# A change to a kernel

A Trainium2 kernel in raw Bass. Each change is traced through the code before it is run; then its result is given, and at the end why.

## The inputs

The reference program's inputs, by name, type and shape:

~~~text
x: float32 [2, 512, 256]
ctx_1024: float32 [2, 1024, 256]
mask_1x1xSxS2_ik0: int32 [1, 1, 512, 1024]
mask_BxSxS2_bk0: bool [2, 512, 1024]
L0_xattn_Wq: float32 [256, 256]
L0_xattn_bq: float32 [256]
L0_xattn_Wk: float32 [256, 256]
L0_xattn_bk: float32 [256]
L0_xattn_Wv: float32 [256, 256]
L0_xattn_bv: float32 [256]
L0_xattn_Wo: float32 [256, 256]
L0_xattn_bo: float32 [256]
L0_ffn_w_red: float32 [256, 16]
L0_ffn_wg: float32 [8, 16]
L0_ffn_W1: float32 [8, 256, 512]
L0_ffn_b1: float32 [8, 512]
L0_ffn_W2: float32 [8, 512, 256]
L0_ffn_b2: float32 [8, 256]
L1_xattn_Wq: float32 [256, 256]
L1_xattn_Wk: float32 [256, 256]
L1_xattn_Wv: float32 [256, 256]
L1_xattn_gq: float32 [256]
L1_xattn_bq: float32 [256]
L1_xattn_gk: float32 [256]
L1_xattn_bk: float32 [256]
L1_xattn_gv: float32 [256]
L1_xattn_bv: float32 [256]
L1_ffn_sg: float32 [704, 256]
L1_ffn_su: float32 [704, 256]
L1_ffn_sd: float32 [256, 704]
L1_ffn_rg: float32 [7, 704, 256]
L1_ffn_ru: float32 [7, 704, 256]
L1_ffn_rd: float32 [7, 256, 704]
L1_ffn_wr: float32 [7, 256]
L1_ffn_rb: float32 [7]
~~~

## The kernel

This version passes the check below. Parts that the changes do not touch are left out, as marked.

~~~python
from contextlib import ExitStack
import concourse.bass as bass
from concourse import mybir
F32 = mybir.dt.float32
BF16 = mybir.dt.bfloat16
I32 = mybir.dt.int32
U32 = mybir.dt.uint32
U8 = mybir.dt.uint8
ALU = mybir.AluOpType
ACT = mybir.ActivationFunctionType
AX = mybir.AxisListType.X
D = 256
H = 16
HD = 16
NB = 2
S = 512
SK = 1024
FK = 256
NT = NB * S // 128
VW = HD + 1
VT = H * VW + 16
E0, F0 = 8, 512
E1, F1 = 7, 704
# ... lines 24 to 30 left out
SLOT = 2 * 2 * F1 + NJ1 * D
# ... lines 32 to 35 left out
MAGIC = float(0x5F3759DF)
CONSTS = 14
class Steps:
    def __init__(self, sem, n=0):
        self.sem, self.n = sem, n
    def up(self):
        self.n += 1
        return self.sem, 1
    def now(self):
        return self.sem, self.n
def build(nc, A, out):
# ... lines 47 to 49 left out
    def sem(name):
        if name not in made:
            made[name] = ctx.enter_context(nc.semaphore(name))
        return made[name]
    def sb(name, shape, dt):
        return ctx.enter_context(nc.sbuf_tensor(name, shape, dt))
    X = sb("X", [128, NT, D], F32)
    XT = sb("XT", [128, 2, NT * 128], F32)
# ... lines 58 to 62 left out
    BC = sb("BC", [128, 2, D], F32)
# ... lines 64 to 66 left out
    VR = sb("VR", [128, 8 * VT], F32)
    VV = VR[:, :].rearrange("p (t v) -> p t v", v=VT)
# ... lines 69 to 77 left out
    W = sb("W", [128, 8 * SLOT], F32)
    a0 = 4 * SLOT
    QT = W[:, a0:a0 + 4096].rearrange("p (g n) -> p g n", g=NG)
    KT = W[:, a0 + 4096:a0 + 6144].rearrange("p (g n) -> p g n", g=NG)
# ... lines 82 to 88 stand in the diff
    OB = W[:, a0 + 12288:a0 + 14336].rearrange("p (i q c) -> p i q c", i=2, c=D)
    OS = W[:, a0 + 16384:a0 + 17408].rearrange("p (i n) -> p i n", i=2)
    KTg = W[:, a0:a0 + 2048].rearrange("p (k n) -> p k n", k=2)
    QTg = W[:, a0 + 2048:a0 + 3072].rearrange("p (k n) -> p k n", k=2)
# ... lines 93 to 95 left out
    NRg = W[:, a0 + 7168:a0 + 8192].rearrange("p (t c) -> p t c", c=D)
    MIg = W[:, a0 + 8192:a0 + 9216].bitcast(I32)
    MUg = W[:, a0 + 8192:a0 + 8448].bitcast(U8)
    m0i = W[:, 0:4096].bitcast(I32).rearrange("p (q n) -> p q n", q=4)
# ... lines 100 to 106 stand in the diff
        mt.append(W[:, o + 512:o + 768])
    bsf = W[0:8, a0 + 14336:a0 + 15104]
    bsp = W[0:8, a0 + 15104:a0 + 16256].bitcast(BF16).rearrange("p (s n) -> p s n", s=3)
    Y2 = XT[:, :, :].rearrange("p k n -> p (k n)").rearrange("p (t c) -> p t c", c=D)
    ident = sb("ident", [128, 128], F32)
# ... lines 112 to 118 left out
    MV = sb("MV", [128, 16, 2], F32)
    ST = sb("ST", [128, 16, 6], F32)
    NW = sb("NW", [128, 5, 16], F32)
# ... lines 122 to 144 left out
    tei = sb("tei", [128, TILES1 + 1], I32)
    posf = sb("posf", [128, 2, NT], F32)
# ... lines 147 to 159 stand in the diff
    ys = nc.dram_tensor("scratch_y", [TILES1 * 128, D], F32).ap()
    x_v = A["x"].rearrange("(t p) c -> p t c", p=128)
# ... lines 162 to 170 left out
    LAYER0 = {"rows_dve": 4, "rows_act": 4, "rowsT_0": 2, "rowsT_1": 2, "rows_turned": 4, "logits_ps": 1, "logits": 1, "lg": 1,
# ... lines 172 to 178 stand in the diff
    STATS = {"x0_0": 1, "x0_1": 2, "rows0_0": 3, "rows0_1": 4, "keys1": 5, "vals1": 6, "x1_0": 7, "x1_1": 8, "q1_0": 9, "q1_1": 10,
             "rows1_0": 11, "rows1_1": 12}
    def at(l, name, n):
        return sem(name), l * LAYER0[name] + n
    def turn4(bank, rows, k):
        for t in range(4):
            m = pe.transpose(PS[:, bank, t * 128:(t + 1) * 128], rows[t][:, k * 128:(k + 1) * 128], ident[:, :])
        return m
# ... lines 187 to 199 left out
    def heads(rows):
        return rows.rearrange("p (h v) -> p h v", v=32)[:, :, 0:HD]
    def by_head(row):
        return row.rearrange("p (h d) -> p h d", d=HD)
    def half(bank, j):
        return PS[:, bank, (j % 2) * 256:(j % 2 + 1) * 256]
    def projected(bank, j, wi, src, c):
        for k in range(2):
            m = pe.matmul(half(bank, j), src[:, k, c:c + 128], WP[:, wi, k, :], start=(k == 0), stop=(k == 1))
        return m
    own = Steps(sem("dve_own"))
# ... lines 211 to 227 stand in the diff
            if come[i]:
                dve.wait_ge(*come[i])
            dve.bn_stats(ST[:, c0 + i, :], srcs[i]).then_inc(*v.up())
        dve.wait_ge(*v.now())
# ... lines 232 to 239 stand in the diff
        return act.activation(dst, src, ACT.Identity, bias=NW[:, 4, i:i + 1], scale=NW[:, 2, i:i + 1])
# ... lines 241 to 244 left out
    def load_rows(l):
        for i, n in enumerate(["bv", "bo"] if l == 0 else ["gv", "bv"]):
            sp.dma_start(BC[:, i, :], row_bc(A[f"L{l}_xattn_{n}"])).then_inc(sem("bc"), 16)
# ... lines 248 to 250 left out
                     A["L0_ffn_W1"][e].rearrange("(k p) n -> p k n", p=128)).then_inc(sem(f"w_{e}"), 16)
# ... lines 252 to 256 left out
        up = W[:, o:o + 4 * F1].rearrange("p (k w n) -> p k w n", k=2, w=2)
# ... lines 258 to 296 left out
        dve.scalar_tensor_tensor(kt, val, cols[:, 10, 0:1], kt, ALU.mult, ALU.add).then_inc(sem("masked"), 1)
# ... lines 298 to 312 left out
    def pool_start():
# ... lines 314 to 327 left out
        for dst, pattern, by in ((iota_e, [[1, 8]], 0), (iota_j, [[128, 8]], 0), (iota_t, [[1, TILES1]], 0), (rowe, [[0, 1]], 1)):
# ... lines 329 to 335 stand in the diff
            pool.tensor_tensor(bsf, bsf, bsp[:, s, :], ALU.subtract).then_inc(sem("bias_parts"), 1)
# ... lines 337 to 341 left out
        pool.dma_start(BS[:, :], bd.rearrange("s e n -> (s e) n")).then_inc(sem("bs"), 16)
# ... lines 343 to 352 stand in the diff
        act.wait_ge(sem("stats"), STATS["x0_0"])
        for i in (2, 3):
            normal_act(i, XN[:, i, :], X[:, i, :]).then_inc(sem("xn_act"), 1)
# ... lines 356 to 359 left out
        act.activation(XT[:, 0, 0:512], PS[:, 6, :], ACT.Copy).then_inc(sem("xt_0"), 1)
        for g in range(2, 4):
            keys_out(0, g, g)
        act.wait_ge(sem("stats"), STATS["x0_1"])
        for i in (6, 7):
            normal_act(i, XN[:, i, :], X[:, i, :]).then_inc(sem("xn_act"), 1)
# ... lines 366 to 380 left out
    def queries_out(l, b, g, bank):
        act.wait_ge(*at(l, "q_ps", 4 * b + g + 1))
        act.activation(QT[:, g, 512 * b:512 * b + 512], PS[:, bank, :], ACT.Identity, bias=cb[:, (0, 3)[l], g:g + 1],
                       scale=cols[:, 0, g:g + 1] if l == 0 else cb[:, 2, g:g + 1]).then_inc(sem("qt"), 1)
    def pe_start():
# ... lines 386 to 397 left out
        def queries(b, g):
# ... lines 399 to 404 left out
            projected_heads(bank, 1, g, XT[:, :, 512 * b:512 * b + 512]).then_inc(sem("q_ps"), 1)
# ... lines 406 to 409 left out
        keys(3)
# ... lines 411 to 416 stand in the diff
            if j % 2:
# ... lines 418 to 422 left out
        pe.wait_ge(*at(0, "qt", 4))
# ... lines 424 to 431 stand in the diff
        dve.tensor_tensor(cb[:, 0, :], cols[:, 4, :], cols[:, 0, :], ALU.mult).then_inc(*v.up())
# ... lines 433 to 438 left out
        dve.wait_ge(*v.now())
        dve.tensor_tensor(cb[:, 1, :], cb[:, 1, :], cols[:, 3, :], ALU.add).then_inc(sem("col_bias"), 1)
        settle(v, dve.memset(VR[:, 0:4 * VT], 1.0))
        for b in range(NB):
            tiles = range(4 * b, 4 * b + 4)
            statistics(v, [X[:, t, :] for t in tiles], [(sem(f"x{b}"), 16)] * 4, 4 * b).then_inc(sem("stats"), 1)
            dve.wait_ge(sem("stats"), STATS[f"x0_{b}"])
            for i in (4 * b, 4 * b + 1):
# ... lines 447 to 453 stand in the diff
                              half(4 + j // 2, j).rearrange("p (h d) -> p h d", d=HD),
                              BC[:, 0, :].rearrange("p (h d) -> p h d", d=HD), ALU.add).then_inc(sem("vals"), 1)
        dve.wait_ge(*at(0, "turned", 4))
        dve.tensor_copy(XT[:, 1, 512:1024], PS[:, 7, :]).then_inc(sem("xt_1"), 1)
# ... lines 458 to 460 left out
        for _ in range(2):
            settle(v, dve.tensor_scalar(junk[0:24, :], rowe[:, :], 8.0, -8.0, ALU.is_ge, ALU.mult))
            settle(v, dve.tensor_tensor(rowe[:, :], rowe[:, :], junk[0:24, :], ALU.add))
        dve.tensor_reduce(hm[:, :], ident[:, :].rearrange("p (h d) -> p h d", d=HD), AX, ALU.add).then_inc(*v.up())
        key_counts_dve(v, 0, 0, 4)
        dve.tensor_scalar(mval0, mc[0][:, 0, :], 0.0, -1.0e30, ALU.is_equal, ALU.mult).then_inc(*v.up())
# ... lines 467 to 487 stand in the diff
            b, g, u = s // 4, s % 4, 8 * s + i
            j, r = i % 4, 32 * (i % 4)
# ... lines 490 to 495 stand in the diff
                c = 512 * b + 128 * (2 * (i // 4) + q)
                m = pe.matmul(PS[:, u % 3, q * FK:(q + 1) * FK], QT[r:r + 32, g, c:c + 128],
                              KT[r:r + 32, g, b * FK:(b + 1) * FK], start=True, stop=True)
            m.then_inc(sem("m_full"), 1)
        def turn_max(s):
            nonlocal uses7
# ... lines 502 to 507 stand in the diff
            uses7 += 1
        def weights(s, i):
            b, g, u = s // 4, s % 4, 8 * s + i
            kb, r = i // 4, 32 * (i % 4)
            if i == 0:
                pe.wait_ge(*at(l, "free7", uses7))
            if u >= 3:
                pe.wait_ge(*at(l, "e_free", u - 2))
            pe.matmul(PS[:, 3 + u % 3, :], KT[r:r + 32, g, b * FK + kb * 128:b * FK + (kb + 1) * 128],
                      QT[r:r + 32, g, 512 * b:512 * (b + 1)], start=True, stop=True).then_inc(sem("e_full"), 1)
        def outputs(s):
            nonlocal uses6
            b, g = s // 4, s % 4
            if uses6:
                pe.wait_ge(*at(l, "free6", uses6))
            pe.wait_ge(*at(l, "e_free", 8 * s + 8))
            for kb in range(2):
                for j in range(4):
                    h = 4 * g + j
                    m = pe.matmul(PS[32 * j:32 * j + 32, 6, :], VV[:, 2 * b + kb, h * VW:h * VW + 32], PX[s % 2][:, 4 * kb + j, :],
                                  start=(kb == 0), stop=(kb == 1), skip_group_check=True)
            m.then_inc(sem("full6"), 1)
            uses6 += 1
            assert uses6 == out_use(l, s)
        def turn_out(s):
            nonlocal uses7
            pe.wait_ge(*at(l, "free6", uses6))
            pe.wait_ge(*at(l, "free7", uses7))
            for q in range(4):
                m = pe.transpose(PS[:, 7, q * 128:(q + 1) * 128], OS[:, s % 2, q * 128:(q + 1) * 128], ident[:, :])
            m.then_inc(sem("full7"), 1)
# ... lines 539 to 567 stand in the diff
            pe.wait_ge(*at(1, "qt", 4))
# ... lines 569 to 571 left out
        for s in range(8):
            more = s < 7
            if more:
# ... lines 575 to 598 stand in the diff
                scores(s + 1, 6)
# ... lines 600 to 620 stand in the diff
        front_turn(l, 1)
        front_logits(l, 1)
    def dve_attend(l, v):
        uses7 = 0
        def top(s, i):
            u = 8 * s + i
            dve.wait_ge(*at(l, "m_full", u + 1))
            q, c = 2 * (i // 4), 32 * (i % 4) + ROW_MAX
            dve.tensor_reduce(NM[:, s % 2, q:q + 2, c], PS[:, u % 3, :].rearrange("p (q n) -> p q n", q=2), AX, ALU.max
                              ).then_inc(sem("m_free"), 1)
        def add_max(s):
# ... lines 632 to 634 left out
            qt = QT[:, s % 4, 512 * (s // 4):512 * (s // 4) + 512]
            dve.tensor_tensor(qt, qt, PS[:, 7, :], ALU.add).then_inc(sem("free7"), 1)
        def divide(s):
            nonlocal uses7
            b, g = s // 4, s % 4
            uses7 += 1
            dve.wait_ge(*at(l, "full7", uses7))
            o = PS[:, 7, :].rearrange("p (q j v) -> p q j v", q=4, v=32)
            settle(v, dve.reciprocal(rlf[:, :, :], o[:, :, :, HD]))
# ... lines 644 to 650 stand in the diff
        def close_turn(b):
            nonlocal uses7
            uses7 += 1
# ... lines 654 to 708 stand in the diff
        else:
            close(1)
        front_rows(l, v, 1)
        front_take(l, 1)
    def act_attend(l):
        def weights(s, i):
            u = 8 * s + i
            act.wait_ge(*at(l, "e_full", u + 1))
            if s >= 2 and i == 0:
                act.wait_ge(*at(l, "full6", out_use(l, s - 2)))
# ... lines 719 to 767 stand in the diff
            pe.wait_ge(*at(1, "xn_act", 2 * b + 2))
            for k in range(2):
                if b:
                    pe.wait_ge(*at(1, f"xt_{k}", 1))
                turn4(6 + k, [XN[:, 4 * b + j, :] for j in range(4)], k).then_inc(sem("turned"), 1)
# ... lines 773 to 784 left out
        pe.wait_ge(sem("q1_rows"), 4)
# ... lines 786 to 792 left out
            statistics(v, [X[:, t, :] for t in tiles], [None] * 4, 4 * b).then_inc(sem("stats"), 1)
            dve.wait_ge(sem("stats"), STATS[f"x1_{b}"])
            for i in (4 * b, 4 * b + 1):
                normal_dve(i, XN[:, i, :], X[:, i, :]).then_inc(sem("xn_dve"), 1)
# ... lines 797 to 810 left out
                   ).then_inc(sem("stats"), 1)
        dve.wait_ge(sem("stats"), STATS["q1_0"])
        for j in range(2):
            normal_dve(8 + j, heads(RB[0][:, j, :]), by_head(half(4, j))).then_inc(sem("q1_rows"), 1)
        dve.wait_ge(*at(1, "turned", 4))
        dve.tensor_copy(XT[:, 1, 512:1024], PS[:, 7, :]).then_inc(sem("xt_1"), 1)
    def act_queries1():
        def x_rows(b):
            act.wait_ge(sem("stats"), STATS[f"x1_{b}"])
            for i in (4 * b + 2, 4 * b + 3):
                normal_act(i, XN[:, i, :], X[:, i, :]).then_inc(sem("xn_act"), 1)
        x_rows(0)
        act.wait_ge(*at(1, "turned", 1))
        act.activation(XT[:, 0, 0:512], PS[:, 6, :], ACT.Copy).then_inc(sem("xt_0"), 1)
        x_rows(1)
        act.wait_ge(sem("stats"), STATS["q1_0"])
        for j in range(2, 4):
# ... lines 828 to 833 stand in the diff
                           ).then_inc(sem("q1_raw"), 1)
# ... lines 835 to 851 stand in the diff
    def pe_general(l):
        asked, answered = sem(f"g{l}_asked"), sem(f"g{l}_answered")
        turns = 0
        def turn():
            nonlocal turns
            if turns:
                pe.wait_ge(answered, turns)
            turns += 1
        def outputs(h):
            for kb in range(8):
                m = pe.matmul(PS[:, 4, h * VW:(h + 1) * VW], PTg[:, kb * 128:(kb + 1) * 128], VV[:, kb, h * VW:(h + 1) * VW],
                              start=(kb == 0), stop=(kb == 7))
            return m
# ... lines 865 to 868 left out
        for b in range(NB):
# ... lines 870 to 891 left out
            for qb in range(4):
# ... lines 893 to 908 left out
                if l == 0:
                    c0 = (4 * b + qb) * 128
# ... lines 911 to 917 left out
    def dve_general(l, v):
        asked, answered = sem(f"g{l}_asked"), sem(f"g{l}_answered")
# ... lines 920 to 926 left out
        def normal_rows(gamma):
            statistics(v, [half(2 + j // 2, j) for j in range(4)], [None] * 4).then_inc(*v.up())
            dve.wait_ge(*v.now())
# ... lines 930 to 933 left out
            return m
# ... lines 935 to 941 stand in the diff
            dve.wait_ge(sem("vv1"), 4)
        dve.wait_ge(*at(l, "bc", 32))
# ... lines 944 to 947 left out
        bc = [BC[:, i, :].rearrange("p (h d) -> p h d", d=HD) for i in range(2)]
        for b in range(NB):
# ... lines 950 to 990 left out
            for qb in range(4):
# ... lines 992 to 1013 left out
                if l == 1:
                    dve.tensor_tensor(x, x, ob, ALU.add).then_inc(*v.up())
                    masked_keys(0).then_inc(answered, 1)
                    continue
                masked_keys(0).then_inc(answered, 1)
                turn()
# ... lines 1020 to 1027 stand in the diff
            dve.wait_ge(sem("stats"), STATS["q1_1"])
        if l == 0:
            for i, name in enumerate(LAYER0_FAST):
                dve.memset(ST[:, i, 0:1], 0.0).then_inc(sem(name), LAYER0_FAST[name])
                dve.wait_ge(sem(name), LAYER0_FAST[name])
        dve.wait_ge(*v.now())
# ... lines 1034 to 1041 left out
    def sp_general(l):
# ... lines 1043 to 1049 left out
        for b in range(NB):
# ... lines 1051 to 1054 left out
            for qb in range(4):
# ... lines 1056 to 1058 left out
                else:
                    sp.dma_start(MUg, A["mask1"][b, qb * 128:(qb + 1) * 128, :]).then_inc(sem(f"g{l}_mask"), 16)
# ... lines 1061 to 1065 left out
    def front_turn(l, b):
        pe.wait_ge(*at(l, "rows_dve", 2 * b + 2))
        pe.wait_ge(*at(l, "rows_act", 2 * b + 2))
# ... lines 1069 to 1093 stand in the diff
        tiles = range(4 * b, 4 * b + 4)
        statistics(v, [X[:, t, :] for t in tiles], [None] * 4, 4 * b).then_inc(sem("stats"), 1)
        dve.wait_ge(sem("stats"), STATS[f"rows{l}_{b}"])
        for i in (4 * b, 4 * b + 1):
# ... lines 1098 to 1109 stand in the diff
        if l == 0:
            dve.tensor_copy(lg, ps).then_inc(sem("logits"), 1)
        else:
# ... lines 1113 to 1118 stand in the diff
        for i in (4 * b + 2, 4 * b + 3):
# ... lines 1120 to 1126 stand in the diff
        def pe_any():
            pe_general(l)
# ... lines 1129 to 1131 left out
        def dve_any():
            v = Steps(sem(f"dve_a{l}"))
            dve_general(l, v)
            for b in range(NB):
                dve.wait_ge(*v.now())
                front_rows(l, v, b)
                front_take(l, b)
        def act_any():
            act_general(l)
# ... lines 1141 to 1150 stand in the diff
        r2 = R2[:, :, 0:n]
        settle(v, dve.tensor_tensor(r2, P, bb(top, n), ALU.not_equal))
        settle(v, dve.scalar_tensor_tensor(r2, r2, 100.0, iota_e[:, 0:n].unsqueeze(1).to_broadcast([128, NT, n]), ALU.mult, ALU.add))
# ... lines 1154 to 1174 left out
    def routes(v, l, n, choices, oh_all, counts):
# ... lines 1176 to 1207 left out
        total, way, more = ends[:, n - 1:n], ne[:, 1, 0:1], ne[:, 1, 1:2]
# ... lines 1209 to 1231 left out
    def act_ffn0():
# ... lines 1233 to 1235 left out
        act.activation(mu1, m1i, ACT.Copy).then_inc(sem("mu"), 1)
        act.wait_ge(sem("pads"), 1)
        act.wait_ge(sem("stats"), STATS["keys1"])
        for j in range(2, 4):
            normal_act(j, heads(RB[0][:, j, :]), by_head(half(3, j))).then_inc(sem("nk_rows"), 1)
        act.wait_ge(sem("stats"), STATS["vals1"])
        for j in range(2, 4):
            normal_act(4 + j, NV[:, j, :], half(5, j)).then_inc(sem("nv_rows"), 1)
    def pool_ffn0():
# ... lines 1245 to 1250 stand in the diff
        pe.wait_ge(sem("wp_0"), 16)
        for j in range(4):
            m = projected(2 + j // 2, j, 0, CTf, KCOLS[j])
# ... lines 1254 to 1263 left out
        for _ in softmax_rows(v, 0, E0):
            pass
        for _ in first_max(v, R1[:, :, 0:E0], E0, oh, gw[:, 0, :], rs[:, 4, :]):
            pass
        for _ in routes(v, 0, E0, [oh], oh, COUNTS0):
# ... lines 1269 to 1273 left out
                   ).then_inc(sem("stats"), 1)
        dve.wait_ge(sem("pads"), 1)
        dve.wait_ge(sem("stats"), STATS["keys1"])
# ... lines 1277 to 1279 left out
                   ).then_inc(sem("stats"), 1)
        dve.wait_ge(sem("stats"), STATS["vals1"])
        for j in range(2):
            normal_dve(4 + j, NV[:, j, :], half(4, j)).then_inc(sem("nv_rows"), 1)
# ... lines 1284 to 1296 left out
            def up(i):
                bk = i % 2
                pe.wait_ge(sem("xs_ready"), i + 1)
                if i < E0:
                    pe.wait_ge(*at(0, f"w_{i}", 32))
                if i > 1:
                    pe.wait_ge(sem("gelu"), i - 1)
                pe.matmul(PS[:, bk, :], OHE[0:24, i, :], BS[:, 0:F0], start=True, stop=False)
                for k in range(2):
                    m = pe.matmul(PS[:, bk, :], XS[:, i % 2, k, :], W[:, bass.ds(hold[i] * EXP0 + k * F0, F0)],
                                  start=False, stop=(k == 1))
                m.then_inc(sem("up"), 1)
# ... lines 1309 to 1327 left out
                        pe.wait_ge(sem("nv_rows"), 4)
# ... lines 1329 to 1341 left out
            pe.wait_ge(sem("bs"), 16)
# ... lines 1343 to 1357 left out
                act.wait_ge(sem("up"), i + 1)
# ... lines 1359 to 1376 left out
                    dve.wait_ge(sem("up"), i - 1)
# ... lines 1378 to 1550 left out
        for _ in steps:
# ... lines 1552 to 1713 left out
def laid_out(i, np):
# ... lines 1715 to 1721 left out
    for n in ("Wq", "Wk", "Wv", "Wo"):
        a[f"L0_xattn_{n}T"] = c(i[f"L0_xattn_{n}"].T)
    for n in ("Wq", "Wk"):
# ... lines 1725 to 1735 stand in the diff
        a[n + "T"] = c(i["L1_ffn_" + n].transpose(0, 2, 1))
# ... lines 1737 to 1750 left out
~~~

## The check

Each version is built for the chip and then run in the instruction-level simulator with its race detector on. The run must end, and the outputs must be finite and agree with the reference within bounds. A version can fail by a data race, a semaphore race, a deadlock, NaN or inf, wrong values, a read of memory that it has not written, or a refusal by the build. The simulator fills memory that was never written with NaN and refuses most reads of bytes that still belong to an earlier tile.

## Change 1, to the kernel above

~~~diff
--- before.py
+++ after.py
@@ -82,7 +82,7 @@
     PX = [PR[:, :].rearrange("p (i n) -> p i n", i=8), W[:, a0 + 6144:a0 + 10240].rearrange("p (i n) -> p i n", i=8)]
     NM = W[:, a0 + 10240:a0 + 11264].rearrange("p (i q n) -> p i q n", i=2, q=4)
     RB = [W[:, o:o + 2048].rearrange("p (t c) -> p t c", c=32 * H) for o in (a0 + 7168, a0 + 14336)]
-    RW = W[:, a0 + 16384:a0 + 17408].rearrange("p (t c) -> p t c", c=D)
+    RW = W[:, a0 + 11264:a0 + 12288].rearrange("p (t c) -> p t c", c=D)
     WH = W[:, 7168:9216].rearrange("p (i k n) -> p i k n", i=2, k=2)
     NV = W[:, a0 + 11264:a0 + 12288].rearrange("p (t c) -> p t c", c=D)
     mval0 = W[:, a0 + 11264:a0 + 11520]
@@ -100,7 +100,6 @@
     mu0 = W[:, 4096:6144].bitcast(BF16).rearrange("p (q n) -> p q n", q=4)
     mu1 = W[:, a0:a0 + 4096].bitcast(BF16).rearrange("p (q n) -> p q n", q=8)
     m1i = W[:, a0 + 14336:a0 + 16384].bitcast(U8).rearrange("p (q n) -> p q n", q=8)
-    xrT = W[0:16, a0 + 11264:a0 + 12288]
     mc, mt = [], []
     for o in (6144, a0 + 6144):
         mc.append(W[:, o:o + 512].rearrange("p (q n) -> p q n", q=2))
@@ -147,13 +146,14 @@
     posi = sb("posi", [128, 2, NT], I32)
     gw = sb("gw", [128, 2, NT], F32)
     rs = sb("rs", [128, 6, NT], F32)
-    wred = sb("wred", [128, 2, 16], F32)
+    wrT = sb("wrT", [16, D], F32)
+    ones16 = sb("ones16", [16, 128], F32)
+    WGC = sb("WGC", [128, 2, 8], F32)
     wr = sb("wr", [128, 2, E1], F32)
     rbb = sb("rbb", [128, E1], F32)
-    wg = sb("wg", [8, 16], F32)
-    wgs = sb("wgs", [8, 8], F32)
-    wgn = sb("wgn", [8, 16], F32)
     wgT = sb("wgT", [16, 8], F32)
+    wgq = sb("wgq", [16, 8], F32)
+    wgs = sb("wgs", [128, 3, 8], F32)
     PS = ctx.enter_context(nc.psum_tensor("PS", [128, 8, 512], F32))
     bd = nc.dram_tensor("scratch_bias", [3, 8, 768], BF16).ap()
     xs = nc.dram_tensor("scratch_x", [TILES1 * 128, D], F32).ap()
@@ -172,7 +172,7 @@
               "ex": 1, "onehot": 1, "ranks": 1, "counts": 1, "pos": 1, "tiles": 1, "scattered": 16 * NT, "flag": 1, "count": 1,
               "counted": 1, "bc": 32, "wp_1": 16, "wp_3": 16, "xt_0": 2, "xt_1": 2, "turned": 4,
               "xn_dve": 4, "xn_act": 4, "m": 16, "mu": 1, "kt": 4, "qt": 8, "q_ps": 8, "k_ps": 4}
-    LAYER0_FAST = {"masked": 4, "m_full": 64, "m_free": 64, "e_full": 64, "e_free": 64, "full6": 12, "free6": 12, "full7": 20, "free7": 20}
+    LAYER0_FAST = {"masked": 4, "m_full": 64, "m_free": 64, "e_full": 64, "e_free": 64, "full6": 10, "free6": 10, "full7": 18, "free7": 18}
     LAYER0.update(LAYER0_FAST)
     LAYER0.update({f"w_{e}": 32 for e in range(8)})
     LAYER0.update({f"got_{t}": 16 for t in range(NT)})
@@ -211,17 +211,17 @@
     def settle(v, ins):
         ins.then_inc(*v.up())
         dve.wait_ge(*v.now())
-    def inverse_root(v, c0, n):
+    def inverse_root_steps(v, c0, n):
         var = MV[:, c0:c0 + n, 1]
         a, b, y, t = (NW[:, i, c0:c0 + n] for i in range(4))
         dve.tensor_scalar(a, var, EPS, -0.5, ALU.add, ALU.mult).then_inc(*v.up())
         settle(v, dve.tensor_scalar(b, var, EPS, None, ALU.add))
         settle(v, dve.tensor_scalar(y.bitcast(I32), b.bitcast(I32), -0.5, MAGIC, ALU.mult, ALU.add))
         for _ in range(3):
+            yield
             settle(v, dve.tensor_tensor(t, y, y, ALU.mult))
             settle(v, dve.tensor_tensor(t, t, a, ALU.mult))
             settle(v, dve.scalar_tensor_tensor(y, t, 1.5, y, ALU.add, ALU.mult))
-        return y
     def statistics(v, srcs, come, c0=0):
         n = len(srcs)
         for i in range(n):
@@ -232,8 +232,9 @@
         for i in range(n):
             dve.bn_aggr(MV[:, c0 + i, :], ST[:, c0 + i, :]).then_inc(*v.up())
         dve.wait_ge(*v.now())
-        y = inverse_root(v, c0, n)
-        return dve.scalar_tensor_tensor(NW[:, 4, c0:c0 + n], MV[:, c0:c0 + n, 0], -1.0, y, ALU.mult, ALU.mult)
+        for _ in inverse_root_steps(v, c0, n):
+            pass
+        return dve.scalar_tensor_tensor(NW[:, 4, c0:c0 + n], MV[:, c0:c0 + n, 0], -1.0, NW[:, 2, c0:c0 + n], ALU.mult, ALU.mult)
     def normal_dve(i, dst, src):
         return dve.tensor_scalar(dst, src, MV[:, i, 0:1], NW[:, 2, i:i + 1], ALU.subtract, ALU.mult)
     def normal_act(i, dst, src):
@@ -329,7 +330,7 @@
             pool.iota(dst[:, :], pattern=pattern, base=0, channel_multiplier=by,
                       allow_small_or_imprecise_dtypes=True).then_inc(c, 1)
         pool.memset(NM[:, :, :, :], 0.0).then_inc(c, 1)
-        pool.wait_ge(sem("small"), 48)
+        pool.wait_ge(sem("small"), 32)
         pool.tensor_copy(bsp[:, 0, :], bsf).then_inc(sem("bias_parts"), 1)
         for s in range(2):
             pool.wait_ge(sem("bias_parts"), 2 * s + 1)
@@ -343,10 +344,10 @@
     def act_start():
         act.dma_start(cols[:, :, :], A["cols"]).then_inc(sem("col"), 16)
         load_keys0()
-        act.dma_start(wg[:, :], A["L0_ffn_wg"]).then_inc(sem("small"), 16)
+        act.dma_start(wgT[:, :], A["L0_ffn_wgT"]).then_inc(sem("small2"), 16)
         act.dma_start(bsf[:, 0:F0], A["L0_ffn_b1"]).then_inc(sem("small"), 16)
         act.dma_start(bsf[:, F0:F0 + D], A["L0_ffn_b2"]).then_inc(sem("small"), 16)
-        act.dma_start(wred[:, :, :], A["L0_ffn_w_red"].rearrange("(k p) g -> p k g", p=128)).then_inc(sem("small2"), 16)
+        act.dma_start(wrT[:, :], A["L0_ffn_w_redT"]).then_inc(sem("small2"), 16)
         act.dma_start(wr[:, :, :], A["L1_ffn_wrT"].rearrange("(k p) g -> p k g", p=128),
                       allow_slow_non_contiguous=True).then_inc(sem("small2"), 16)
         act.dma_start(rbb[:, :], row_bc(A["L1_ffn_rb"])).then_inc(sem("small2"), 16)
@@ -411,6 +412,11 @@
         pe.wait_ge(sem("wh1"), 16)
         for g in range(NG):
             queries(0, g)
+        pe.wait_ge(sem("wg_sq"), 1)
+        pe.wait_ge(*at(0, "qt", 3))
+        for k in range(2):
+            pe.matmul(PS[:, 2, k * 8:(k + 1) * 8], wrT[:, k * 128:(k + 1) * 128], wgT[:, :], start=True, stop=True)
+        pe.matmul(PS[:, 2, 16:24], ones16[:, :], wgq[:, :], start=True, stop=True).then_inc(sem("wg_ps"), 1)
         pe.wait_ge(*at(0, "wp_1", 16))
         for j in range(4):
             m = projected(4 + j // 2, j, 1, CTf, KCOLS[j])
@@ -424,8 +430,6 @@
         pe.wait_ge(*at(0, "counted", 1))
         for g in range(NG):
             queries(1, g)
-        pe.wait_ge(sem("wg_dve"), 1)
-        pe.transpose(PS[0:16, 7, 0:8], wgn[:, :], ident[0:8, 0:8]).then_inc(sem("wgT_turned"), 1)
     def dve_start():
         v = own
         dve.wait_ge(sem("col"), 16)
@@ -447,7 +451,26 @@
                 normal_dve(i, XN[:, i, :], X[:, i, :]).then_inc(sem("xn_dve"), 1)
         dve.wait_ge(*at(0, "turned", 2))
         dve.tensor_copy(XT[:, 1, 0:512], PS[:, 7, :]).then_inc(sem("xt_1"), 1)
+        dve.memset(ones16[:, :], 1.0).then_inc(*v.up())
+        dve.wait_ge(*v.now())
+        dve.wait_ge(sem("small2"), 64)
+        dve.tensor_tensor(wgq[:, :], wgT[:, :], wgT[:, :], ALU.mult).then_inc(sem("wg_sq"), 1)
         dve.wait_ge(*at(0, "bc", 32))
+        dve.wait_ge(*at(0, "xn_act", 4))
+        dve.wait_ge(*at(0, "xn_dve", 4))
+        dve.tensor_tensor(X[:, :, :], X[:, :, :], BC[:, 1, :].unsqueeze(1).to_broadcast([128, NT, D]), ALU.add
+                          ).then_inc(sem("x_bo"), 1)
+        dve.wait_ge(sem("wg_ps"), 1)
+        y, t, a = (wgs[:, i, :] for i in range(3))
+        settle(v, dve.tensor_scalar(a, PS[:, 2, 16:24], 1e-8, None, ALU.max))
+        settle(v, dve.tensor_scalar(y.bitcast(I32), a.bitcast(I32), -0.5, MAGIC, ALU.mult, ALU.add))
+        for _ in range(4):
+            settle(v, dve.tensor_tensor(t, y, y, ALU.mult))
+            settle(v, dve.tensor_tensor(t, t, a, ALU.mult))
+            settle(v, dve.tensor_scalar(t, t, -0.5, 1.5, ALU.mult, ALU.add))
+            settle(v, dve.tensor_tensor(y, y, t, ALU.mult))
+        dve.tensor_tensor(WGC[:, :, :], PS[:, 2, 0:16].rearrange("p (k e) -> p k e", k=2),
+                          y.unsqueeze(1).to_broadcast([128, 2, 8]), ALU.mult).then_inc(sem("wgc"), 1)
         for j in range(4):
             dve.wait_ge(sem("vals_ps"), j // 2 + 1)
             dve.tensor_tensor(VV[:, j, 0:H * VW].rearrange("p (h v) -> p h v", v=VW)[:, :, 0:HD],
@@ -467,21 +490,8 @@
         flag_dve(v, 0, 1)
         dve.wait_ge(*at(0, "kt", 4))
         mask_keys(0, 0)
-        dve.wait_ge(sem("small"), 48)
-        settle(v, dve.tensor_tensor(wgn[:, :], wg[:, :], wg[:, :], ALU.mult))
-        settle(v, dve.tensor_reduce(wgs[:, 0:1], wgn[:, :], AX, ALU.add))
-        settle(v, dve.tensor_scalar(wgs[:, 1:2], wgs[:, 0:1], 1e-8, None, ALU.max))
-        settle(v, dve.tensor_scalar(wgs[:, 2:3].bitcast(I32), wgs[:, 1:2].bitcast(I32), -0.5, MAGIC, ALU.mult, ALU.add))
-        for _ in range(4):
-            settle(v, dve.tensor_tensor(wgs[:, 3:4], wgs[:, 2:3], wgs[:, 2:3], ALU.mult))
-            settle(v, dve.tensor_tensor(wgs[:, 3:4], wgs[:, 3:4], wgs[:, 1:2], ALU.mult))
-            settle(v, dve.tensor_scalar(wgs[:, 3:4], wgs[:, 3:4], -0.5, 1.5, ALU.mult, ALU.add))
-            settle(v, dve.tensor_tensor(wgs[:, 2:3], wgs[:, 2:3], wgs[:, 3:4], ALU.mult))
-        dve.tensor_scalar(wgn[:, :], wg[:, :], wgs[:, 2:3], None, ALU.mult).then_inc(sem("wg_dve"), 1)
-        dve.wait_ge(sem("wgT_turned"), 1)
-        dve.tensor_copy(wgT[:, :], PS[0:16, 7, 0:8]).then_inc(sem("wg_dve"), 1)
     def out_use(l, s):
-        return s + 1 + (2 if l == 0 and s >= 5 else 0)
+        return s + 1 + (1 if l == 0 and s >= 5 else 0)
     def pe_attend(l):
         uses6 = uses7 = 0
         def scores(s, i):
@@ -490,6 +500,8 @@
             if i == 0:
                 if l == 0:
                     pe.wait_ge(*at(0, "masked", min(s, 3) + 1))
+                elif s > 3:
+                    pe.wait_ge(*at(1, "qt", 4 + s - 3))
             if u >= 3:
                 pe.wait_ge(*at(l, "m_free", u - 2))
             for q in range(2):
@@ -502,6 +514,8 @@
             pe.wait_ge(*at(l, "m_free", 8 * s + 8))
             if uses7:
                 pe.wait_ge(*at(l, "free7", uses7))
+            if l == 1 and 2 < s < 7:
+                pe.wait_ge(*at(1, "qt", 4 + s - 2))
             for q in range(4):
                 m = pe.transpose(PS[:, 7, q * 128:(q + 1) * 128], NM[:, s % 2, q, :], ident[:, :])
             m.then_inc(sem("full7"), 1)
@@ -539,29 +553,29 @@
             uses7 += 1
         def close_turn(b):
             nonlocal uses6, uses7
-            if b == 0:
-                pe.wait_ge(*at(0, "wp_3", 16))
             pe.wait_ge(*at(l, "free7", uses7))
             pe.wait_ge(*at(l, "free6", uses6))
             for k in range(2):
                 turn4(6 + k, [OB[:, b, j, :] for j in range(4)], k).then_inc(sem(("full6", "full7")[k]), 1)
             uses6, uses7 = uses6 + 1, uses7 + 1
         def close_project(b):
-            nonlocal uses6, uses7
+            pe.wait_ge(*at(0, "wp_3", 16))
             pe.wait_ge(*at(l, "free6", uses6))
             pe.wait_ge(*at(l, "free7", uses7))
+            pe.wait_ge(*at(l, "m_free", 64))
+            if b:
+                pe.wait_ge(*at(l, "e_free", 64))
             for j in range(4):
-                m = projected(6 + j // 2, j, 3, XT, b * 512 + 128 * j)
+                m = projected(4 * b + j // 2, j, 3, XT, b * 512 + 128 * j)
                 if j % 2:
-                    m.then_inc(sem(("full6", "full7")[j // 2]), 1)
-            uses6, uses7 = uses6 + 1, uses7 + 1
+                    m.then_inc(sem("closed"), 1)
         def late_queries(g):
             nonlocal uses7
             pe.wait_ge(sem("q1_rows"), 8)
             pe.wait_ge(*at(l, "free7", uses7))
             turned_heads(7, RB[1], g).then_inc(sem("q_ps"), 1)
-            pe.wait_ge(*at(1, "qt", 4 + g + 1))
         if l == 0:
+            pe.wait_ge(sem("wgc"), 1)
             pe.wait_ge(*at(0, "qt", 8))
         else:
             pe.wait_ge(*at(1, "masked", 4))
@@ -575,24 +589,16 @@
                 scores(s + 1, 0)
                 scores(s + 1, 1)
             turn_max(s)
-            if l == 0 and s == 6:
+            if l == 0 and s == 7:
                 close_project(0)
-            if more:
-                scores(s + 1, 2)
-            weights(s, 0)
-            if more:
-                scores(s + 1, 3)
-            weights(s, 1)
             if s == 1 and l == 1:
                 pe.wait_ge(sem("vv1"), 4)
             if s:
                 outputs(s - 1)
-            if more:
-                scores(s + 1, 4)
-            weights(s, 2)
-            if more:
-                scores(s + 1, 5)
-            weights(s, 3)
+            for i in range(4):
+                if more:
+                    scores(s + 1, 2 + i)
+                weights(s, i)
             if s:
                 turn_out(s - 1)
             if more:
@@ -600,21 +606,17 @@
             weights(s, 4)
             if more:
                 scores(s + 1, 7)
-            for i in range(5, 8):
-                weights(s, i)
-            if s in (1, 2) and l == 1:
-                late_queries(2 * s - 2)
-                late_queries(2 * s - 1)
+            weights(s, 5)
+            if l == 1 and 1 < s < 6:
+                late_queries(s - 2)
+            weights(s, 6)
+            weights(s, 7)
             if s == 5 and l == 0:
                 close_turn(0)
-        pe.wait_ge(*at(l, "free6", uses6))
-        pe.wait_ge(*at(l, "free7", uses7))
+        outputs(7)
         front_turn(l, 0)
-        pe.wait_ge(*at(l, "rowsT_0", 1))
-        outputs(7)
+        turn_out(7)
         front_logits(l, 0)
-        pe.wait_ge(*at(l, "rowsT_1", 1))
-        turn_out(7)
         if l == 0:
             close_turn(1)
             close_project(1)
@@ -644,7 +646,6 @@
             dst = OB[:, b, :, 64 * g:64 * (g + 1)].rearrange("p q (j d) -> p q j d", d=HD)
             dve.tensor_tensor(dst, o[:, :, :, 0:HD], bb(rlf[:, :, :], HD), ALU.mult).then_inc(sem("free7"), 1)
         def close(b):
-            nonlocal uses7
             x = X[:, 4 * b:4 * b + 4, :]
             dve.wait_ge(*at(l, "free7", uses7))
             settle(v, dve.tensor_tensor(x, x, OB[:, b, :, :], ALU.add))
@@ -654,55 +655,63 @@
             dve.wait_ge(*at(l, "full7", uses7))
             dve.tensor_copy(XT[:, 1, b * 512:(b + 1) * 512], PS[:, 7, :]).then_inc(sem("free7"), 1)
         def close_project(b):
-            nonlocal uses7
-            uses7 += 1
             dve.wait_ge(sem("x_bo"), 1)
-            use6 = (7, 12)[b]
             for j in range(2):
-                dve.wait_ge(*at(l, ("full6", "full7")[j], (use6, uses7)[j]))
+                dve.wait_ge(sem("closed"), 2 * b + j + 1)
                 xj = X[:, 4 * b + 2 * j:4 * b + 2 * j + 2, :]
-                dve.tensor_tensor(xj, xj, PS[:, 6 + j, :].rearrange("p (t c) -> p t c", c=D), ALU.add
-                                  ).then_inc(sem(("free6", "free7")[j]), 1)
-            dve.wait_ge(*at(l, "free6", use6))
-            dve.wait_ge(*at(l, "free7", uses7))
+                dve.tensor_tensor(xj, xj, PS[:, 4 * b + j, :].rearrange("p (t c) -> p t c", c=D), ALU.add).then_inc(*v.up())
+            dve.wait_ge(*v.now())
         def late_queries():
+            c0 = 12
             dve.wait_ge(sem("q1_raw"), 2)
-            dve.wait_ge(sem("pads"), 2)
-            statistics(v, [RW[:, j, :] for j in range(4)], [None] * 4, 12).then_inc(sem("stats"), 1)
+            for i in range(4):
+                dve.bn_stats(ST[:, c0 + i, :], RW[:, i, :]).then_inc(*v.up())
+                yield
+            dve.wait_ge(*v.now())
+            for i in range(4):
+                dve.bn_aggr(MV[:, c0 + i, :], ST[:, c0 + i, :]).then_inc(*v.up())
+            yield
+            dve.wait_ge(*v.now())
+            for _ in inverse_root_steps(v, c0, 4):
+                yield
+            dve.scalar_tensor_tensor(NW[:, 4, c0:c0 + 4], MV[:, c0:c0 + 4, 0], -1.0, NW[:, 2, c0:c0 + 4], ALU.mult, ALU.mult
+                                     ).then_inc(sem("stats"), 1)
             dve.wait_ge(sem("stats"), STATS["q1_1"])
-            for j in range(2):
-                normal_dve(12 + j, heads(RB[1][:, j, :]), by_head(RW[:, j, :])).then_inc(sem("q1_rows"), 1)
         for i in range(8):
             top(0, i)
             if l == 0 and i < 3:
                 mask_keys(0, 1 + i)
+        late = late_queries() if l == 1 else iter(())
         for s in range(8):
             more = s < 7
             if more:
                 top(s + 1, 0)
                 top(s + 1, 1)
             add_max(s)
-            if l == 0 and s == 6:
+            if l == 0 and s == 7:
                 close_project(0)
             if more:
                 for i in range(2, 6):
                     top(s + 1, i)
+                    if s < 2:
+                        next(late, None)
             if s:
                 divide(s - 1)
             if more:
                 top(s + 1, 6)
+                next(late, None)
                 top(s + 1, 7)
-            if s == 0 and l == 1:
-                late_queries()
-            if s == 5:
-                if l == 0:
-                    close_turn(0)
-                else:
-                    close(0)
-            if s == 6:
+            if s == 1:
+                for _ in late:
+                    pass
+            if s == 5 and l == 0:
+                close_turn(0)
+            if s == 5 and l == 1:
+                close(0)
+            if s == 7:
                 front_rows(l, v, 0)
+        divide(7)
         front_take(l, 0)
-        divide(7)
         if l == 0:
             close_turn(1)
             close_project(1)
@@ -719,49 +728,35 @@
             act.activation(PX[s % 2][:, i, :], PS[:, 3 + u % 3, :], ACT.Exp).then_inc(sem("e_free"), 1)
         def take_out(s):
             act.wait_ge(*at(l, "full6", out_use(l, s)))
-            if s == 0 and l == 1:
-                act.wait_ge(sem("q1_rows"), 8)
             act.activation(OS[:, s % 2, :], PS[:, 6, :], ACT.Copy).then_inc(sem("free6"), 1)
         def close_turn(b):
-            act.wait_ge(*at(l, "full6", (6, 11)[b]))
+            act.wait_ge(*at(l, "full6", (6, 10)[b]))
             act.activation(XT[:, 0, b * 512:(b + 1) * 512], PS[:, 6, :], ACT.Copy).then_inc(sem("free6"), 1)
-        def late_queries():
+        def late_rows(j):
             act.wait_ge(sem("stats"), STATS["q1_1"])
-            for j in range(2, 4):
-                normal_act(12 + j, heads(RB[1][:, j, :]), by_head(RW[:, j, :])).then_inc(sem("q1_rows"), 1)
+            act.wait_ge(sem("pads"), 2)
+            normal_act(12 + j, heads(RB[1][:, j, :]), by_head(RW[:, j, :])).then_inc(sem("q1_rows"), 1)
         for s in range(8):
-            weights(s, 0)
-            weights(s, 1)
             if s:
                 take_out(s - 1)
-            for i in range(2, 8):
+            for i in range(8):
                 weights(s, i)
-            if s == 0 and l == 1:
-                late_queries()
-            if s in (1, 2) and l == 1:
-                queries_out(1, 1, 2 * s - 2, 7)
-                queries_out(1, 1, 2 * s - 1, 7)
+                if l == 1 and s == 2 and i < 4:
+                    late_rows(i)
+            if l == 1 and 1 < s < 6:
+                queries_out(1, 1, s - 2, 7)
             if s == 5 and l == 0:
                 close_turn(0)
+        take_out(7)
         front_scale(l, 0)
         front_copy(l, 0)
-        take_out(7)
         if l == 0:
-            act.wait_ge(sem("reduced"), 1)
-            act.activation(xrT[:, 0:512], PS[0:16, 0, :], ACT.Copy).then_inc(sem("reduced_out"), 1)
             close_turn(1)
         front_scale(l, 1)
         front_copy(l, 1)
     def sp_attend(l):
         for i in range(3):
             prefetch(l, i)
-    def pool_attend(l):
-        if l == 0:
-            pool.wait_ge(*at(0, "xn_dve", 4))
-            pool.wait_ge(*at(0, "xn_act", 4))
-            pool.wait_ge(*at(0, "bc", 32))
-            pool.tensor_tensor(X[:, :, :], X[:, :, :], BC[:, 1, :].unsqueeze(1).to_broadcast([128, NT, D]), ALU.add
-                               ).then_inc(sem("x_bo"), 1)
     def pe_queries1():
         def turn_x(b):
             pe.wait_ge(*at(1, "xn_dve", 2 * b + 2))
@@ -828,6 +823,12 @@
             normal_act(8 + j, heads(RB[0][:, j, :]), by_head(half(5, j))).then_inc(sem("q1_rows"), 1)
         act.wait_ge(*at(1, "turned", 3))
         act.activation(XT[:, 0, 512:1024], PS[:, 6, :], ACT.Copy).then_inc(sem("xt_0"), 1)
+        act.wait_ge(sem("vv1_pads"), 1)
+        act.wait_ge(sem("vals_pool"), 8)
+        for j in range(4):
+            act.activation(VV[:, j, 0:H * VW].rearrange("p (h v) -> p h v", v=VW)[:, :, 0:HD], by_head(NV[:, j, :]), ACT.Copy
+                           ).then_inc(sem("vv1"), 1)
+        act.wait_ge(sem("vv1"), 4)
         for i in range(2):
             act.wait_ge(sem("q1_ps"), 3 + i)
             act.activation(RW[:, 2 * i:2 * i + 2, :], PS[:, 2 + i, :].rearrange("p (t c) -> p t c", c=D), ACT.Copy
@@ -835,17 +836,8 @@
         for g in range(NG):
             queries_out(1, 0, g, (0, 1, 6, 7)[g])
     def pool_queries1():
-        settled = sem("vals_pool")
         pool.memset(RB[1], 0.0).then_inc(sem("pads"), 1)
-        pool.memset(VR[:, 0:4 * VT], 1.0).then_inc(settled, 1)
-        pool.wait_ge(*at(1, "bc", 32))
-        pool.wait_ge(sem("nv_rows"), 4)
-        for j in range(4):
-            pool.tensor_tensor(NV[:, j, :], NV[:, j, :], BC[:, 0, :], ALU.mult).then_inc(settled, 1)
-            pool.wait_ge(settled, j + 2)
-            pool.tensor_tensor(VV[:, j, 0:H * VW].rearrange("p (h v) -> p h v", v=VW)[:, :, 0:HD],
-                               NV[:, j, :].rearrange("p (h d) -> p h d", d=HD),
-                               BC[:, 1, :].rearrange("p (h d) -> p h d", d=HD), ALU.add).then_inc(sem("vv1"), 1)
+        pool.memset(VR[:, 0:4 * VT], 1.0).then_inc(sem("vv1_pads"), 1)
     def general_turns(l):
         block = 2 * H + 1 + (2 if l == 0 else 0)
         return 8 + 4 * block, [8 + qb * block for qb in range(4)]
@@ -935,7 +927,7 @@
         if l == 0:
             dve.wait_ge(sem("bd"), 16)
             dve.wait_ge(*at(0, "qt", 8))
-            dve.wait_ge(sem("wg_dve"), 2)
+            dve.wait_ge(sem("x_bo"), 1)
         else:
             dve.wait_ge(*at(1, "qt", 4))
             dve.wait_ge(sem("q1_raw"), 2)
@@ -1020,8 +1012,7 @@
                 c0 = (4 * b + qb) * 128
                 dve.tensor_copy(XT[:, :, c0:c0 + 128], PS[:, 7, 0:256].rearrange("p (k n) -> p k n", k=2)).then_inc(answered, 1)
                 turn()
-                settle(v, dve.tensor_tensor(x, x, PS[:, 7, 256:512], ALU.add))
-                dve.tensor_tensor(x, x, BC[:, 1, :], ALU.add).then_inc(answered, 1)
+                dve.tensor_tensor(x, x, PS[:, 7, 256:512], ALU.add).then_inc(answered, 1)
         dve.wait_ge(answered, turns)
         if l == 1:
             dve.memset(ST[:, 15, 0:1], 0.0).then_inc(sem("stats"), 1)
@@ -1069,25 +1060,18 @@
         for k in range(2):
             if b:
                 pe.wait_ge(*at(l, f"rowsT_{k}", 1))
-            turn4(6 + k, [OB[:, b, j, :] for j in range(4)], k).then_inc(sem("rows_turned"), 1)
+            turn4(k, [OB[:, b, j, :] for j in range(4)], k).then_inc(sem("rows_turned"), 1)
     def front_logits(l, b):
         for k in range(2):
             pe.wait_ge(*at(l, f"rowsT_{k}", b + 1))
-        pe.wait_ge(sem("small2"), 48)
+        pe.wait_ge(sem("small2"), 64)
         if l == 0:
+            pe.wait_ge(sem("wgc"), 1)
+        n, w = ((E0, WGC), (E1, wr))[l]
+        for t in range(4 * b, 4 * b + 4):
             for k in range(2):
-                m = pe.matmul(PS[0:16, b, :], wred[:, k, :], XT[:, k, b * 512:(b + 1) * 512], start=(k == 0), stop=(k == 1))
-            m.then_inc(sem("reduced"), 1)
-            if b:
-                pe.wait_ge(sem("reduced_out"), 2)
-                pe.wait_ge(sem("wg_dve"), 2)
-                for t in range(NT):
-                    m = pe.matmul(PS[:, 2, t * 8:(t + 1) * 8], xrT[:, t * 128:(t + 1) * 128], wgT[:, :], start=True, stop=True)
-        else:
-            for t in range(4 * b, 4 * b + 4):
-                for k in range(2):
-                    m = pe.matmul(PS[:, 2, t * 8:t * 8 + E1], XT[:, k, t * 128:(t + 1) * 128], wr[:, k, :],
-                                  start=(k == 0), stop=(k == 1))
+                m = pe.matmul(PS[:, 2, t * 8:t * 8 + n], XT[:, k, t * 128:(t + 1) * 128], w[:, k, :],
+                              start=(k == 0), stop=(k == 1))
         if b:
             m.then_inc(sem("logits_ps"), 1)
     def front_rows(l, v, b):
@@ -1098,12 +1082,9 @@
             normal_dve(i, OB[:, i // 4, i % 4, :], X[:, i, :]).then_inc(sem("rows_dve"), 1)
     def front_take(l, b):
         dve.wait_ge(*at(l, "rows_turned", 2 * b + 2))
-        dve.tensor_copy(XT[:, 1, b * 512:(b + 1) * 512], PS[:, 7, :]).then_inc(sem("rowsT_1"), 1)
+        dve.tensor_copy(XT[:, 1, b * 512:(b + 1) * 512], PS[:, 1, :]).then_inc(sem("rowsT_1"), 1)
         if b == 0:
             return
-        if l == 0:
-            dve.wait_ge(sem("reduced"), 2)
-            dve.tensor_copy(xrT[:, 512:1024], PS[0:16, 1, :]).then_inc(sem("reduced_out"), 1)
         n = (E0, E1)[l]
         ps, lg = PS[:, 2, 0:64].rearrange("p (t e) -> p t e", e=8)[:, :, 0:n], LG[:, :, 0:n]
         dve.wait_ge(*at(l, "logits_ps", 1))
@@ -1113,6 +1094,7 @@
             dve.tensor_tensor(lg, ps, rbb[:, :].unsqueeze(1).to_broadcast([128, NT, E1]), ALU.add).then_inc(sem("logits"), 1)
         dve.wait_ge(*at(l, "logits", 1))
         dve.wait_ge(*at(l, "rows_act", 4))
+        dve.wait_ge(sem("bs"), 16)
         dve.memset(junk[:, :], 0.0).then_inc(sem("join"), 1)
     def front_scale(l, b):
         act.wait_ge(sem("stats"), STATS[f"rows{l}_{b}"])
@@ -1120,7 +1102,7 @@
             normal_act(i, OB[:, i // 4, i % 4, :], X[:, i, :]).then_inc(sem("rows_act"), 1)
     def front_copy(l, b):
         act.wait_ge(*at(l, "rows_turned", 2 * b + 1))
-        act.activation(XT[:, 0, b * 512:(b + 1) * 512], PS[:, 6, :], ACT.Copy).then_inc(sem("rowsT_0"), 1)
+        act.activation(XT[:, 0, b * 512:(b + 1) * 512], PS[:, 0, :], ACT.Copy).then_inc(sem("rowsT_0"), 1)
     def attention(l):
         def dve_fast():
             dve_attend(l, Steps(sem(f"dve_a{l}")))
@@ -1141,10 +1123,7 @@
             for b in range(NB):
                 front_scale(l, b)
                 front_copy(l, b)
-                if l == 0 and b == 0:
-                    act.wait_ge(sem("reduced"), 1)
-                    act.activation(xrT[:, 0:512], PS[0:16, 0, :], ACT.Copy).then_inc(sem("reduced_out"), 1)
-        return {1: (lambda: pe_attend(l), dve_fast, lambda: act_attend(l), lambda: pool_attend(l), lambda: sp_attend(l)),
+        return {1: (lambda: pe_attend(l), dve_fast, lambda: act_attend(l), lambda: None, lambda: sp_attend(l)),
                 0: (pe_any, dve_any, act_any, lambda: None, lambda: sp_general(l))}
     def first_max(v, P, n, oh, top, idx):
         settle(v, dve.tensor_reduce(top, P, AX, ALU.max))
@@ -1245,6 +1224,13 @@
         pool.wait_ge(sem("join"), 1)
         pool.memset(RB[0], 0.0).then_inc(sem("pads"), 1)
         scatter(0, 1)
+        pool.wait_ge(*at(1, "bc", 32))
+        pool.wait_ge(sem("nv_rows"), 4)
+        for i, op in enumerate((ALU.mult, ALU.add)):
+            for j in range(4):
+                if i:
+                    pool.wait_ge(sem("vals_pool"), j + 1)
+                pool.tensor_tensor(NV[:, j, :], NV[:, j, :], BC[:, i, :], op).then_inc(sem("vals_pool"), 1)
     def pe_ffn0():
         pe.wait_ge(sem("join"), 1)
         routes_pe(0, E0)
@@ -1725,11 +1711,12 @@
         w = np.zeros((D, H, 32), np.float32)
         w[:, :, 0:HD] = i[f"L0_xattn_{n}"].T.reshape(D, H, HD)
         a[f"L0_xattn_{n}H"] = w.reshape(D, 32 * H)
-    for n in ("L0_xattn_bq", "L0_xattn_bk", "L0_xattn_bv", "L0_xattn_bo", "L0_ffn_w_red", "L0_ffn_wg", "L0_ffn_W1",
+    for n in ("L0_xattn_bq", "L0_xattn_bk", "L0_xattn_bv", "L0_xattn_bo", "L0_ffn_W1",
               "L0_ffn_b1", "L0_ffn_W2", "L0_ffn_b2", "L1_xattn_Wq", "L1_xattn_Wk", "L1_xattn_Wv", "L1_xattn_gq",
               "L1_xattn_bq", "L1_xattn_gk", "L1_xattn_bk", "L1_xattn_gv", "L1_xattn_bv", "L1_ffn_rb"):
         a[n] = c(i[n])
-    a["L1_ffn_wrT"] = c(i["L1_ffn_wr"].T)
+    for n in ("L1_ffn_wr", "L0_ffn_w_red", "L0_ffn_wg"):
+        a[n + "T"] = c(i[n].T)
     for n in ("sg", "su", "sd"):
         a[n + "T"] = c(i["L1_ffn_" + n].T)
     for n in ("rg", "ru", "rd"):
~~~

### Trace

**1. Hunks in order.**
- `RW` moves to a0+11264:12288, the bytes of `NV` and `mval0`. `xrT` is removed.
- New tiles `wrT` [16,256], `ones16`, `WGC`, `wgq`; `wgs` becomes [128,3,8].
- `full6`/`free6` go 12→10, `full7`/`free7` 20→18.
- `inverse_root` becomes a generator.
- `small` 48→32; `wgT` and `wrT` load on `small2`, now 64.
- `pe_start`: three matmuls into bank 2, `wg_sq`, `wg_ps`.
- `dve_start`: `ones16`, `wgq`, the `bo` add to `X` (`x_bo`), `WGC` (`wgc`).
- `out_use` offset 2→1; new `qt` waits in `scores` and `turn_max`.
- `close_project` uses banks 0,1 and 4,5 with `closed`; batch 0 moves to s==7.
- PE, DVE and ACT attend loops are reordered; late queries move to s=2..5; `late_rows` on ACT.
- `pool_attend` is removed; the `VV` fill moves to ACT; `NV` scaling to `pool_ffn0`.
- General path waits `x_bo`; `front_turn` uses banks 0,1; `front_logits` uses `WGC`; a `bs` wait; host transposes.

**2. Small loads.** `small` gets two DMAs (32), `small2` four (64). Each printed wait names the full count. The `bs` DMA follows Pool's `small` wait and is not gated by `join`, so the new wait is reachable.

**3. Bank 2 in the start.** `wrT[:, 128k:]` is [16,128] against `wgT` [16,8], giving [128,8]. The three groups are single matmuls on columns 0:8, 8:16, 16:24; `start=True` clears bits, not data. DVE reads after `wg_ps`, carried by the last matmul. `pe.wait_ge(sem("wgc"), 1)` keeps `scores` off bank 2. The bank `queries` chooses is in lines left out. `dve.wait_ge(*v.now())` covers `ones16` before `wg_sq`. The `X` add waits for `xn_act` 4 and `xn_dve` 4, the last readers.

**4. Layer 0 counts.** `full6`: `outputs(0..4)` give 1–5, `close_turn(0)` 6, `outputs(5..7)` 7–9, `close_turn(1)` 10. `out_use(0,5)`=7 and `out_use(0,7)`=9 satisfy the assert, and ACT's `(6, 10)` agrees. `full7`: 8 `turn_max` + 8 `turn_out` + 2 = 18. Both constants match.

**5. `close_project(0)`, banks 0,1.** It waits `m_free` 64, reached by `top(7,7)` in DVE's s=6. `free7` 16 arrives with `add_max(7)` and `free6` 7 with `take_out(5)`, past both `XT` copies (`free6` 6, `free7` 12). The next writer of banks 0,1 is `front_turn(0,0)`, behind `rows_dve` 2, which DVE raises after `close_project` ends on `dve.wait_ge(*v.now())`.

**6. Tail banks.** `close_project(1)` writes banks 4,5 after `e_free` 64. `front_logits(l,0)` writes bank 2, last read by `top` u=62; `m_free` 64 was waited in `turn_max(7)`. `front_turn(l,1)` waits both `rowsT_k` 1. `turn_out(7)` waits `free6` = `uses6`, raised by `take_out(7)`, now first in ACT's tail. Does the `XT` overwrite by `front_copy` meet PE's reads? It follows `rows_turned`, issued by PE after `close_project`, and matmuls complete in order.

**7. `outputs(s-1)` moved earlier.** It needs `e_free` 8s, all from ACT's step s-1. ACT now does `take_out(s-1)` first in step s, needing `full6`, which PE gives before `weights(s,0)`. `turn_max(s)` before it waits `free7` from `divide(s-2)` and `m_free` 8s+8, neither behind ACT's step s. No cycle in layer 0.

**8. Layer 1 progress of the late queries.** `late` has 4+1+3 yields. DVE calls `next` five times in s=0 and five in s=1; call 9 issues `stats` 10 (`q1_1`). ACT's `late_rows(0..3)` follow `weights(2,0..3)` and bring `q1_rows` from 4 to 8. PE's `late_queries(0)` stands after `weights(2,5)`, so those are already issued. `scores(4,0)` waits `qt` 5, given by `queries_out(1,1,0,7)` at the end of ACT's s=2, needing `weights(2,7)`, issued earlier. `scores(7,0)` waits `qt` 8, given in s=5. All reachable.

**9. Bank 7 in `late_queries`.** It waits `free7` = `uses7`, which includes `turn_out(s-1)`. The next writer is `turn_max(s+1)`, s+1 = 3..6, waiting `qt` 4+s-2 = 5..8, the matching read. `turn_max(7)` needs none.

**10. `RW` over `NV`.** Pool scales `NV` with `vals_pool` 1–8, each add behind its multiply. ACT waits `vals_pool` 8, copies to `VV`, waits `vv1` 4, then writes `RW`. `vv1_pads` orders the memset of `VR` first. `mval0` is a layer 0 use. `RW` no longer shares `OS`, so dropping `q1_rows` 8 from `take_out` costs nothing there. PE's own reads of `NV` (`pe.wait_ge(sem("nv_rows"), 4)` near line 1328): that wait suggests a PE use of banks or of `NV`; the lines after it are left out. Pool's writes to `NV` now come in the same phase, after the same `nv_rows` 4. If PE reads `NV` there the two are unordered, which the printed lines do not settle.

**11. `RB[1]` against `PX[1]`, `OB`, `OS`.** `RB[1]` is a0+14336:16384; `OB` ends at 14336, `OS` starts at 16384. No overlap. `late_rows` waits `pads` 2 for the memset. The removed `pads` wait on DVE guarded writes DVE no longer makes.

**12. Statistics columns.** `late` uses columns 12–15 of `ST`, `MV`, `NW`; `front_rows` uses 0–7. Interleaved `settle(v, ...)` calls share `v`, each increment counted in issue order and every wait naming the latest count. `divide`'s `rlf` is untouched.

**13. `close(0)` in layer 1.** It waits `free7` = `uses7` and reads `OB[:,0]`, finished by `divide(3)`. `front_rows(1,v,0)` at s==7 writes `OB[:,0]` after the settled add. In layer 0 PE's `close_turn(0)` read of `OB[:,0]` is behind `full7`, waited by DVE; ACT's `front_scale` is behind `stats`.

**14. `BC[:,1]` reload.** The layer 0 reader is now DVE in the start, earlier than Pool was, and chained through `x_bo` into `close_project` and `join`. The SP wait before `load_rows(1)` is left out. Pool reads `BC` after `bc` 64 in `pool_ffn0`; if that load is issued after the FFN phase's barrier this would block, and the issue point is left out.

**15. `x_bo` and general path.** The general path drops its second `bo` add and waits `x_bo` 1, so the bias enters once. `LAYER0_FAST` supplies the new totals; `closed` is used only in the fast layer 0. Mathematically XT·(w_red·wgᵀ)/‖wg‖ equals the old two-stage product up to rounding.

**16. Weighing.** Counts, banks and wait chains on the printed lines all close. The riskiest new access is ACT's write of `RW` over `NV`, closed by `act.wait_ge(sem("vv1"), 4)`; next is bank 7 reuse, closed by the `qt` wait in `turn_max`. The open points of steps 3, 10 and 14 rest on omitted lines, where a race would be the likeliest fault. The forecast is a pass.

Verdict before the run: it passes the check (chance of passing: 62 in 100).

### Result

The version passed the check. It also gave the right result on a Trainium2 chip.

## Why change 1 passed

A near version failed with a data race:

~~~text
RaceCondition: Single-core race (core 0)
READ(W) without proper synchronization with prior op WRITE(W) which is Activation instruction #175, but this READ is only synchronized with Activation instructions through #174.
Prior Instruction I-16187 : ACT Activation wait:S[full6]>=12 out=[dt.float32@W_set+34304:[[34816, 128], [1, 512]]] in=[dt.float32@PS_set+3072:[[4096, 128], [1, 512]], 0, 1, 0] func=ActivationFunctionType.Copy  update:S[free6]++1
[cut]
~~~

From that version to this one:

~~~diff
--- before.py
+++ after.py
@@ -83,5 +83,5 @@
     NM = W[:, a0 + 10240:a0 + 11264].rearrange("p (i q n) -> p i q n", i=2, q=4)
     RB = [W[:, o:o + 2048].rearrange("p (t c) -> p t c", c=32 * H) for o in (a0 + 7168, a0 + 14336)]
-    RW = W[:, a0 + 16384:a0 + 17408].rearrange("p (t c) -> p t c", c=D)
+    RW = W[:, a0 + 11264:a0 + 12288].rearrange("p (t c) -> p t c", c=D)
     WH = W[:, 7168:9216].rearrange("p (i k n) -> p i k n", i=2, k=2)
     NV = W[:, a0 + 11264:a0 + 12288].rearrange("p (t c) -> p t c", c=D)
@@ -824,4 +824,10 @@
         act.wait_ge(*at(1, "turned", 3))
         act.activation(XT[:, 0, 512:1024], PS[:, 6, :], ACT.Copy).then_inc(sem("xt_0"), 1)
+        act.wait_ge(sem("vv1_pads"), 1)
+        act.wait_ge(sem("vals_pool"), 8)
+        for j in range(4):
+            act.activation(VV[:, j, 0:H * VW].rearrange("p (h v) -> p h v", v=VW)[:, :, 0:HD], by_head(NV[:, j, :]), ACT.Copy
+                           ).then_inc(sem("vv1"), 1)
+        act.wait_ge(sem("vv1"), 4)
         for i in range(2):
             act.wait_ge(sem("q1_ps"), 3 + i)
@@ -830,9 +836,4 @@
         for g in range(NG):
             queries_out(1, 0, g, (0, 1, 6, 7)[g])
-        act.wait_ge(sem("vv1_pads"), 1)
-        act.wait_ge(sem("vals_pool"), 8)
-        for j in range(4):
-            act.activation(VV[:, j, 0:H * VW].rearrange("p (h v) -> p h v", v=VW)[:, :, 0:HD], by_head(NV[:, j, :]), ACT.Copy
-                           ).then_inc(sem("vv1"), 1)
     def pool_queries1():
         pool.memset(RB[1], 0.0).then_inc(sem("pads"), 1)
~~~

The risk lay in `RW`, the raw layer 1 queries. The original kernel kept `RW` on the bytes of `OS`, protected by `act.wait_ge(sem("q1_rows"), 8)` in `take_out`. The change removes that wait and moves the normalising reads of `RW` to `late_rows` at `s == 2`.

The near version left `RW` on `OS`. The row of 34816 gives `a0` = 17408, so `W_set+34304` is a0+16896: `OS[:, 1, :]`, also `RW[:, 2:4, :]`. `full6>=12` is 10 + `out_use(1, 1)`, so I-16187 is `take_out(1)` of layer 1. The reader is cut from the message. It is likely `late_rows(2)`, whose waits reach only `weights(1, 7)`, the ScalarE instruction before `take_out(1)`. A wait alone would still hand it attention output instead of queries (not run).

The deciding rule comes from the code: two views of the same bytes of `W` must not be live together, and the handover needs a wait or an explicit drain. `RW = W[:, a0 + 11264:a0 + 12288]` leaves `OS` and lands on `NV`. `NV` is finished first: `act.wait_ge(sem("vals_pool"), 8)` follows Pool's writes, the four `VV` copies now precede the `RW` writes, and `act.wait_ge(sem("vv1"), 4)` waits for them to complete.

The trace in hindsight. Step 10 decided it: "`RW` no longer shares `OS`", with `act.wait_ge(sem("vv1"), 4)` closing the overlap with `NV`.

Step 5 is false in "`free7` 16 arrives with `add_max(7)`". The value is 15: eight `turn_max`, six `turn_out` and one `close_turn` precede `close_project(0)`. It still exceeds 12, so the conclusion stands.

Steps 2, 3, 10 and 14 rested on left-out lines: the gate of the `bs` DMA, the bank in `queries`, PE's access after `nv_rows` 4, and the issue point of `load_rows(1)`. The run ended with no race and correct values, which settles those doubts for this version; the chip run also gave the right result.

To carry over. When a change delays the reads of a view of a shared scratch tensor or removes a wait, recompute the byte range of every view over it and find the first write under the other name. If the view moves, check that the previous tenant's last read is waited for before the first new write.
